# A change to a kernel

A Trainium2 kernel in Tile. Each change is traced through the code before it is run; then its result is given, and at the end why.

## The inputs

From the reference program:

~~~python
kernel_name = 'mk_sandwich_d2_jaxref_r8_1cc07a'
~~~

The reference program's inputs, by name, type and shape:

~~~text
L0_attn_hidden_states: float32 [4, 512, 512]
L0_attn_Wq: float32 [512, 512]
L0_attn_Wkv: float32 [512, 32]
L0_attn_Wo: float32 [512, 512]
L0_ffn_q_scales: float32 [512, 16]
L0_ffn_q_vals: int32 [512, 16, 32]
L0_ffn_bias: float32 [512]
L1_attn_Wq: float32 [4096, 512]
L1_attn_Wkr: float32 [512, 512]
L1_attn_Wdk: float32 [512, 512]
L1_attn_Wupk: float32 [512, 512]
L1_attn_Wupv: float32 [1024, 512]
L1_attn_Wo: float32 [512, 4096]
L1_ffn_w_gate: float32 [8, 170, 64]
L1_ffn_w_up: float32 [8, 170, 64]
L1_ffn_w_down: float32 [8, 64, 170]
~~~

## The kernel

This version passes the check below. Parts that the changes do not touch are left out, as marked.

~~~python
from contextlib import ExitStack, nullcontext
import numpy as np
import concourse.bass as bass
import concourse.tile as tile
from concourse import mybir
from concourse.masks import make_identity
F32 = mybir.dt.float32
F32R = mybir.dt.float32r
F16 = mybir.dt.float16
BF = mybir.dt.bfloat16
I32 = mybir.dt.int32
AF = mybir.ActivationFunctionType
ALU = mybir.AluOpType
AX = mybir.AxisListType
PSUM = bass.MemoryType.PSUM
DRAM = bass.MemoryType.DRAM
B, S, D = 4, 512, 512
NT = B * S // 128
KC = D // 128
# ... lines 20 to 32 left out
def f(ap):
    return ap.bitcast(F32)
class Ctx:
    pass
# ... lines 37 to 43 left out
    c.aps = aps
# ... lines 45 to 58 left out
    c.last_pow = nc.gpsimd.tensor_tensor(rs, ve, c.mhalf, ALU.pow)
# ... lines 60 to 65 left out
        for _ in range(n if self.fine else coarse):
            yield
hop = Hop()
def ln_gen(nc, c, pool, src, name="ln_nm"):
# ... lines 70 to 76 left out
    c.last_pow = nc.gpsimd.tensor_tensor(rs, ve, c.mhalf, ALU.pow)
# ... lines 78 to 82 left out
class Tok:
    def __init__(self, n):
        self.n = n
    def take(self):
        while self.n == 0:
            yield
        self.n -= 1
    def give(self):
        self.n += 1
class Bank:
    def __init__(self, pool, tag, tok):
        self.pool, self.tag, self.tok = pool, tag, tok
    def take(self, shape):
        yield from self.tok.take()
        return self.pool.tile(shape, F32, name=self.tag, tag=self.tag)
    def give(self):
        self.tok.give()
def transpose_gen(nc, c, bank, src, dst_h, dst_l):
    ps = yield from bank.take([128, KC, 128])
    for k in range(KC):
        nc.tensor.transpose(ps[:, k, :], src[:, bass.ts(k, 128)], c.ident)
    yield from hop(1)
    nc.scalar.copy(dst_h, ps)
    yield from hop(2)
    nc.vector.tensor_tensor(dst_l, ps, f(dst_h), ALU.subtract)
    bank.give()
    yield from hop(1, 1)
def mm3_gen(nc, ps, lh, ll, rh, rl, ks, hops=2, stop=True):
    n = len(ks)
    for j, k in enumerate(ks):
        nc.tensor.matmul(ps, lh(k), rh(k), start=(j == 0), stop=False)
        nc.tensor.matmul(ps, lh(k), rl(k), start=False, stop=False)
        nc.tensor.matmul(ps, ll(k), rh(k), start=False, stop=(stop and j == n - 1))
# ... lines 116 to 118 left out
def transpose_split(nc, c, ps_pool, src, dst_h, dst_l):
    ps = ps_pool.tile([128, KC, 128], F32, name="mm", tag="mm")
    for k in range(KC):
        nc.tensor.transpose(ps[:, k, :], src[:, bass.ts(k, 128)], c.ident)
    nc.scalar.copy(dst_h, ps)
    nc.vector.tensor_tensor(dst_l, ps, f(dst_h), ALU.subtract)
def mm3(nc, ps, lh, ll, rh, rl, ks):
    n = len(ks)
    for j, k in enumerate(ks):
        nc.tensor.matmul(ps, lh(k), rh(k), start=(j == 0), stop=False)
        nc.tensor.matmul(ps, lh(k), rl(k), start=False, stop=False)
        nc.tensor.matmul(ps, ll(k), rh(k), start=False, stop=(j == n - 1))
class Gens:
    def __init__(self):
        self.q = []
    def add(self, *gs):
        self.q += gs
    def step(self, n=1):
        for _ in range(n):
            if not self.q:
                return
            g = self.q.pop(0)
            try:
                next(g)
                self.q.append(g)
            except StopIteration:
                pass
    def drain(self):
        while self.q:
# ... lines 148 to 150 left out
class A1:
    def __init__(self, tc, nc, c, aps, o_d, xtp, wqp, P):
        self.tc, self.nc, self.c, self.aps, self.o_d = tc, nc, c, aps, o_d
        self.xtp, self.wqp = xtp, wqp
        self.qsp = [P(name="a1qs" + n, bufs=1, side="right") for n in "ab"]
# ... lines 156 to 160 left out
        self.kp = P(name="a1k", bufs=1)
        self.wp = P(name="a1w", bufs=1)
        self.tmp = P(name="a1tmp", bufs=2)
        self.qp = P(name="a1q", bufs=2)
        self.sm = P(name="a1sm", bufs=6)
        self.dp = P(name="a1d", bufs=16, space=DRAM)
        self.mmp = c.mmp
        self.psS = P(name="a1psS", bufs=3, space=PSUM)
        self.psT = P(name="a1psT", bufs=2, space=PSUM)
        self.psO = P(name="a1psO", bufs=1, space=PSUM)
        self.vx, self.ot = {}, {}
        self.projected = self.exped = self.maxed = self.fronted = self.turn = self.ended = 0
        self.queries = set()
        self.q_d = {}
    def load_x0(self):
        xs = self.op.tile([128, 4, D], F32, name="ot", tag="ot")
        for t in range(4):
            self.nc.sync.dma_start(xs[:, t], self.aps["x"][bass.ts(t, 128), :])
        return {t: xs[:, t] for t in range(4)}
    def raw_x(self, i):
        return self.tmp.tile([128, 512], F32, name="x", tag="x", bufs=2)
    def load_x(self, b, t):
        x = self.tmp.tile([128, D], F32, name="x", tag="x", bufs=2)
        self.nc.sync.dma_start(x, self.aps["x"][bass.ts(b * 4 + t, 128), :])
# ... lines 185 to 191 stand in the diff
        raw = self.pp.tile([128, KC, 128], F32, name="pe", tag="pe1")
        nc.scalar.dma_start(raw, r3(aps["a0_wk"]))
        self.raw = self.pp.tile([128, KC, 512], F32, name="pe", tag="pe0")
        for k in range(KC):
            nc.sync.dma_start(self.raw[:, k], r3(aps["a0_wq"])[:, k])
        nc.sync.dma_start(self.c.mask, aps["c_mask"])
        split(nc, self.wk_h, self.wk_l, raw, nc.vector)
    def setup_wq(self):
        for k in range(KC):
            last = split(self.nc, self.wq_h[:, k], self.wq_l[:, k], self.raw[:, k], self.nc.gpsimd)
        return last
    def setup_consts(self):
        nc, aps, wp = self.nc, self.aps, self.wp
# ... lines 205 to 211 stand in the diff
            self.KS.append(k)
            return last
        last = ks(0)
        with self.tc.issue_after(last.ins):
            for m in range(4):
                q = self.qsp[m // 2].tile([128, 4, 512], F32R, name=f"QS{m}")
                nc.gpsimd.dma_start(q[48:64], aps["c_qs"][0, m])
                nc.gpsimd.dma_start(q[112:128], aps["c_qs"][1, m])
# ... lines 220 to 226 stand in the diff
        if x is None:
            x = {}
            for t in range(2):
                x[t] = self.load_x(b, t)
            yield from hop(8)
        while self.projected < 4 * b:
            yield
        xt_h = self.xtp.tile([128, KC, S], F32R, name="xt_h", tag="xt_h")
        xt_l = self.xtp.tile([128, KC, S], F32R, name="xt_l", tag="xt_l")
        self.xt = xt_h, xt_l
        for t in range(4):
            rs, nm = yield from ln_gen(nc, c, self.sm, x[t])
            xn = self.tmp.tile([128, D], F32, name="xn", tag="xn", bufs=3)
            if 1 and b > 0:
                nc.scalar.activation(xn, x[t], AF.Identity, bias=nm, scale=rs)
            else:
                ln_apply(nc, xn, x[t], rs, nm)
            if t + 2 not in x and t < 2:
                x[t + 2] = self.load_x(b, t + 2)
            yield from hop(2)
# ... lines 247 to 253 stand in the diff
            yield from tok.take()
            ps = mmp.tile([128, S], F32, name="mm", tag="mm")
        yield from mm3_gen(nc, ps, lambda k: self.wk_h[:, k], lambda k: self.wk_l[:, k],
                           lambda k: xt_h[:, k], lambda k: xt_l[:, k], range(KC))
        vt = self.qp.tile([32, S], F32, name="vt", tag="ql")
        nc.scalar.copy(vt, ps[32:64])
        yield
        for two in range(2):
            o = 64 * two
            ks = self.KS[b][:, two]
            nc.scalar.activation(ks[o:o + 48], ps[o:o + 48], AF.Copy, scale=0.25)
            yield from hop(3)
            nc.vector.scalar_tensor_tensor(
                ks[o + 32:o + 48], ps[o + 32:o + 48], 0.25, f(ks[o + 32:o + 48]),
                ALU.mult, ALU.subtract)
            yield
        if spare:
            psv = self.psT.tile([128, 4, 32], F32, name="ptv", tag="pt")
        else:
            tok.give()
            yield from tok.take()
            psv = mmp.tile([128, 4, 32], F32, name="mmv", tag="mm")
        for t in range(4):
            nc.tensor.transpose(psv[:, t], vt[:, bass.ts(t, 128)], c.ident[:32, :32])
# ... lines 278 to 281 left out
        if not spare:
            tok.give()
        self.vx[b] = vx
    def qproj(self, b, m):
        nc = self.nc
        while self.fronted <= b:
            yield
        xt_h, xt_l = self.xt
        yield from self.tok.take()
        ps = self.mmp.tile([128, S], F32, name="mm", tag="mm")
        yield from mm3_gen(nc, ps, lambda k: self.wq_h[:, k, bass.ts(m, 128)],
                           lambda k: self.wq_l[:, k, bass.ts(m, 128)],
                           lambda k: xt_h[:, k], lambda k: xt_l[:, k], range(KC))
        self.projected += 1
        qh = self.qp.tile([128, S], F32R, name="qh", tag="qh")
        nc.scalar.copy(qh, ps)
        yield from hop(2)
        ql = self.qp.tile([128, S], F32R, name="ql", tag="ql")
        nc.vector.tensor_tensor(ql, ps, f(qh), ALU.subtract)
        self.tok.give()
        dh = self.dp.tile([128, S], F32, name="qh_d", tag="qh_d")
        nc.sync.dma_start(dh, f(qh))
        dl = self.dp.tile([128, S], F32, name="ql_d", tag="ql_d")
        nc.sync.dma_start(dl, f(ql))
        self.q_d[b, m] = dh, dl
    def qload(self, b, m):
        nc = self.nc
        while (b, m) not in self.q_d:
            yield
        dh, dl = self.q_d.pop((b, m))
        while self.exped < 32 * (b - 1) + 8 * m + 8:
# ... lines 313 to 315 left out
        for two in range(2):
# ... lines 317 to 320 left out
            if b > 0:
                nc.sync.dma_start(f(self.QS[m][o + 58:o + 59]), self.zero)
        for two in range(2):
            o = 64 * two
            last = nc.sync.dma_start(f(self.QS[m][o + 16:o + 32]), vl[two])
        if m == 3 or b > 0:
            self.c.anchor = last
        self.queries.add((b, m))
    def max_tile(self, b, m, j, q):
        nc = self.nc
        two, pr = j // 4, j % 4
        ks = self.KS[b]
        if j == 0 and q == 0:
            assert (b, m) in self.queries
            self.mn = self.sm.tile([128, 8, 4], F32, name="mn", tag="mn", bufs=2)
        ps = self.psS.tile([128, 512], F32, name="ps", tag="ps")
        qs = self.QS[m][:, pr]
        todo = []
        if q == 0 and j < 4:
            p = ps[:, 256:512].rearrange("p (i t) -> p i t", i=2)
            nc.tensor.matmul(p, qs[:, :128], ks[:, :, :128], start=True, stop=True)
            todo += [(j, 0, p[:, 0]), (j + 4, 0, p[:, 1])]
        qb = q + 1
        p = ps[:, :128 * (qb + 1)]
        nc.tensor.matmul(p, qs[:, bass.ts(qb, 128)], ks[:, two, :128 * (qb + 1)], start=True, stop=True)
        for jj, qb, p in todo + [(j, qb, p)]:
            nk = 128 * (qb + 1)
            jk = self.jp.tile([128, 512], BF, name="jk", tag="jk")
            nc.vector.tensor_tensor_reduce(
                out=jk[:, :nk], in0=p, in1=self.c.mask[:, 384 - 128 * qb:512],
                scale=-1.0, scalar=3e38, op0=ALU.add, op1=ALU.min,
# ... lines 352 to 364 stand in the diff
        self.maxed += 8
    def exp_tile(self, v, q):
        nc, c = self.nc, self.c
        b, m, two, kb = v // 32, v // 8 % 4, v // 4 % 2, v % 4
        qb = kb + q
        if qb > 3:
            return
        ks = self.KS[b][:, two]
        if qb == 3:
            self.exped = v + 1
# ... lines 375 to 378 left out
        if self.u >= 32 * B + 2 and self.turn < 3:
            ps = self.psS.tile([128, 512], F32, name="ps", tag="ps").rearrange("p (h t) -> p h t", h=4)
        else:
            ps = self.psT.tile([128, 4, 128], F32, name="pt", tag="pt")
        nc.tensor.matmul(ps, ks[:, bass.ts(kb, 128)], self.QS[m][:, :, bass.ts(qb, 128)],
                         start=True, stop=True)
        e = self.pe[v][:, :, bass.ts(q, 128)]
# ... lines 386 to 389 left out
    def pv(self, v):
        nc = self.nc
        b, m, two, kb = v // 32, v // 8 % 4, v // 4 % 2, v % 4
        pe = self.pe.pop(v)
        if kb == 0:
            self.po = self.psO.tile([128, S], F32, name="po", tag="po")
        po = self.po
        for hh in range(4):
            nc.tensor.matmul(po[32 * hh:32 * hh + 32, 128 * kb:512], self.vx[b][:, kb, :],
                             pe[:, hh], start=(kb == 0), stop=(kb == 3),
                             tile_position=(0, 32 * hh))
        if kb == 3:
            self.gens.append(self.o_piece(b, m, two, po))
    def o_piece(self, b, m, two, po):
        nc = self.nc
        oxt = self.ox.tile([128, S], F32, name="oxt", tag="oxt")
        nc.scalar.copy(oxt, po)
        yield from hop(2)
        if m == 0 and two == 0:
            self.ot[b] = self.op.tile([128, 4, D], F32, name="ot", tag="ot")
        ot = self.ot[b]
        yield from self.tok.take()
        ps = self.mmp.tile([128, 4, 4, 32], F32, name="mm", tag="mm")
        for t in range(4):
            nc.tensor.transpose(ps[:, t].rearrange("p a b -> p (a b)"), oxt[:, bass.ts(t, 128)], self.c.ident)
        yield
        ri = self.sm.tile([128, 4, 4, 1], F32, name="ri", tag="ri")
        nc.vector.reciprocal(ri, ps[:, :, :, 16:17])
        g = m * 2 + two
        nc.vector.tensor_tensor(
            ot[:, :, bass.ts(g, 64)].rearrange("p t (h d) -> p t h d", d=16),
            ps[:, :, :, 0:16], ri.to_broadcast([128, 4, 4, 16]), ALU.mult)
        self.tok.give()
        if g == 7 and b < B - 1:
# ... lines 424 to 430 stand in the diff
        self.tok = Tok(2)
        self.bank = Bank(self.mmp, "mm", self.tok)
        x = self.load_x0()
        self.setup()
        fr = self.front(0, x)
        while True:
            n = self.c.__dict__.get("last_pow")
            next(fr)
            self.npow = getattr(self, "npow", 0) + (self.c.__dict__.get("last_pow") is not n)
            if self.npow == 4:
                break
        with self.tc.issue_after(self.c.last_pow.ins):
            last = self.setup_wq()
        with self.tc.issue_after(last.ins if 0 else self.c.last_pow.ins):
# ... lines 445 to 454 stand in the diff
        for b in range(1, B):
            yield from self.front(b, None)
            for m in range(4):
                yield from self.qproj(b, m)
    def loads(self):
        for b in range(1, B):
            for m in range(4):
                yield from self.qload(b, m)
# ... lines 463 to 468 left out
    def run(self, extra):
        LAG = 12
        total = 32 * B
        self.gens += [self.projections(), self.loads()]
        for u in range(total + LAG + 1):
# ... lines 474 to 478 left out
            for s in range(4):
                if s == 0 and j == 0:
                    mn = self.mn
                if s == 1 and j == 0 and 0 < u <= total:
                    self.gens.append(self.max_end((i - 1) % 4, mn))
# ... lines 484 to 491 left out
                        self.pv(v - 2)
                        self.pv(v - 1)
                self.slot()
        while self.gens:
            self.slot()
class A2:
    def __init__(self, tc, nc, c, aps, a1, o_d, x2_d, xt_d, v_d, wk_d, wv_d, P):
        self.tc, self.nc, self.c, self.aps, self.a1 = tc, nc, c, aps, a1
# ... lines 500 to 515 stand in the diff
    def products(self):
        nc, aps, wp, tok = self.nc, self.aps, self.wp, self.tok
# ... lines 518 to 524 stand in the diff
        yield from load(wd, lambda k: aps["a1_wdk"][bass.ts(k, 128), :])
        for cb in range(3):
            up = [wp.tile([128, KC, 512], F32R, name="up_" + e, tag="w0_" + e) for e in "hl"]
# ... lines 528 to 534 stand in the diff
                yield from mm3_gen(nc, ps, lambda k: wd[0][:, k, bass.ts(i, 128)],
                                   lambda k: wd[1][:, k, bass.ts(i, 128)],
                                   lambda k: up[0][:, k], lambda k: up[1][:, k], range(KC))
                if cb > 0:
                    h, l = self.hl()
                    nc.scalar.copy(h, ps)
                    yield from hop(2)
                    nc.vector.tensor_tensor(l, ps, f(h), ALU.subtract)
                    tok.give()
                    for e, t in enumerate((h, l)):
# ... lines 545 to 547 left out
                for q in range(2):
                    h, l = self.hl()
                    hv, lv = (t.rearrange("p (g a k r) -> p g a k r", g=4, a=2, k=2) for t in (h, l))
                    for kind, src in enumerate((raw, ps)):
                        sv = src[:, bass.ts(q, 256)].rearrange("p (g a r) -> p g a r", g=4, a=2)
                        nc.scalar.copy(hv[:, :, :, kind, :], sv)
                        yield from hop(1)
                        nc.vector.tensor_tensor(lv[:, :, :, kind, :], sv, f(hv[:, :, :, kind, :]),
                                                ALU.subtract)
                    for e, t in enumerate((h, l)):
                        nc.sync.dma_start(
                            self.wk_d[e][4 * q:4 * q + 4, :, i, :].rearrange("g p d -> p g d"),
                            f(t.rearrange("p (g d) -> p g d", g=4)))
                    yield
                tok.give()
    def weights(self):
        yield from self.products()
        yield from self.setup()
        self.ready = True
    def load_wv(self):
        a1 = self.a1
        while a1.projected < 4 * B:
            yield
        wv = []
        for hf, pool in enumerate((a1.xtp, a1.wqp)):
            pair = []
            for e in range(2):
                tag = ("xt_", "wq_")[hf] + "hl"[e]
                t = pool.tile([128, KC, 512], F32R, name="wv_" + "hl"[e], tag=tag)
                self.nc.sync.dma_start(f(t), self.wv_d[e][hf])
                pair.append(t)
                yield
            wv.append(pair)
        self.wv = wv
    def setup(self):
# ... lines 583 to 711 stand in the diff
            yield
        for hf in range(2):
            wh, wl = self.wv[hf]
# ... lines 715 to 721 stand in the diff
            bank.give()
            for i, e in enumerate((h, l)):
# ... lines 724 to 736 stand in the diff
    r = tmp.tile([128, S], F32, name="rp_b", tag="rp_b")
    nc.vector.tensor_tensor(r[0:64], ps[64:128], sin[0:64], ALU.mult)
    nc.vector.tensor_tensor(r[64:128], ps[0:64], sin[64:128], ALU.mult)
    eng.tensor_tensor(a, a, r, ALU.add)
    nc.scalar.copy(dst_h, a)
    eng.tensor_tensor(dst_l, a, f(dst_h), ALU.subtract)
def phase_b(tc, nc, c, aps, xt_d, wk_d, v_d, acc, xp, P, tern, tail):
    if True:
        tmp = P(name="bt", bufs=1)
# ... lines 746 to 755 left out
        sm = P(name="bsm", bufs=8)
        psS = P(name="bS", bufs=3, space=PSUM)
        psT = P(name="bT", bufs=2, space=PSUM)
        psO = P(name="bO", bufs=1, space=PSUM)
        mmp = c.mmp
        W = {}
        X = {}
# ... lines 763 to 765 left out
        def load_w(which, g, j):
            h = 4 * g + j
            pool = wqp if which == "q" else wop
            src = aps["a1_wq"][h] if which == "q" else aps["a1_wo"][h]
            wh = pool.tile([128, 512], F32R, name="w_h", tag="w_h")
            wl = pool.tile([128, 512], F32R, name="w_l", tag="w_l")
            nc.gpsimd.dma_start(wh, src)
            raw = raws.tile([128, 512], F32, name="raw", tag="raw")
            nc.sync.dma_start(raw, src)
            nc.gpsimd.tensor_tensor(wl, raw, f(wh), ALU.subtract)
            W[which, h] = wh, wl
        def load_x(u):
            b = u % 4
            xh = xp["h"].tile([128, KC, S], F32R, name="xh", tag="xh")
            xl = xp["l"].tile([128, KC, S], F32R, name="xl", tag="xl")
            nc.sync.dma_start(f(xh), xt_d[0][b])
            last = nc.sync.dma_start(f(xl), xt_d[1][b])
            X[u] = xh, xl
            return last
        def load_kv(u):
            g, b = u // 4, u % 4
            ts = []
            for i, nm in enumerate(("vh", "vl")):
                t = kvp.tile([128, 4, 128], F32R, name=nm, tag=nm)
                nc.sync.dma_start(f(t), v_d[i][b][g])
                ts.append(t)
            KV[u] = ts
        def load_wk(g):
            W["k", g] = []
            for i, nm in enumerate(("wk_h", "wk_l")):
                t = wkp.tile([128, 512], F32R, name=nm, tag=nm)
                nc.sync.dma_start(f(t), wk_d[i][g])
                W["k", g].append(t)
        def kproj(u):
            wh, wl = W["k", u // 4]
            xh, xl = X[u]
            ps = mmp.tile([128, S], F32, name="mm", tag="mm")
# ... lines 803 to 807 left out
        def qproj(u, j):
            h = 4 * (u // 4) + j
            wh, wl = W["q", h]
            xh, xl = X[u]
            ps = mmp.tile([128, S], F32, name="mm", tag="mm")
            mm3(nc, ps, lambda k: wh[:, bass.ts(k, 128)], lambda k: wl[:, bass.ts(k, 128)],
                lambda k: xh[:, k], lambda k: xl[:, k], range(KC))
            qh = qp.tile([128, S], F32R, name="qh", tag="qh")
            ql = qp.tile([128, S], F32R, name="ql", tag="ql")
            rope(nc, tmp, qh, ql, ps, cosq, sinq, nc.vector if u < 1 else nc.gpsimd)
            Q[u, j] = qh, ql
        PS = {}
        def score(u, qb, j):
# ... lines 821 to 823 left out
            ps = psS.tile([128, 512], F32, name="ps", tag="ps")
            qs = bass.ts(qb, 128)
            s = sp.tile([128, 512], F32, name="s", tag="s")
            mn = sm.tile([128, 1], F32, name="mn", tag="mn")
            if qb == 0:
                hl = ps.rearrange("p (i t) -> p i t", i=4)[:, 0:2]
# ... lines 830 to 847 left out
        O = {}
        PT = {}
        def trans(u, qb, kb):
            pt = psT.tile([128, 4, 128], F32, name="pt", tag="pt")
# ... lines 852 to 858 left out
        def pv(u, qb, kb):
# ... lines 860 to 862 left out
                O[u, qb] = psO.tile([128, 4, 128], F32, name="po", tag="po")
            po = O[u, qb]
# ... lines 865 to 876 left out
            y = mmp.tile([128, D], F32, name="mm", tag="mm")
# ... lines 878 to 885 left out
        first = xp["h"].tile([128, 4, 512], F32, name="first", tag="xh")
# ... lines 887 to 894 left out
        for j in range(4):
            wh, wl = (wqp.tile([128, 512], F32R, name="w_" + e, tag="w_" + e) for e in "hl")
# ... lines 897 to 899 left out
        for j in range(4):
            qproj(0, j)
        for j in range(4):
            load_w("o", 0, j)
        tern.after = load_x(1).ins
        load_kv(1)
        expand = tern.expand()
        pvq = []
        tg = None
        for p in range(NU * 16 + 12):
# ... lines 910 to 921 left out
            if u >= NU - 1 and p >= 16 * NU - 16:
                if tg is None:
# ... lines 924 to 927 left out
            if j == 1 and u + 1 < NU:
                qproj(u + 1, qb)
# ... lines 930 to 935 left out
            todo, pvq = pvq, []
            G1 = G - 1
            if 0 <= G1 < NU * 4 and j <= G1 % 4:
                trans(G1 // 4, G1 % 4, j)
                pvq.append((G1 // 4, G1 % 4, j))
            for t in todo:
                pv(*t)
            G2 = G - 2
            if j == 3 and 0 <= G2 < NU * 4:
                oproj(G2 // 4, G2 % 4)
        for _ in tg:
            pass
HF = 1360
OT = 11
# ... lines 950 to 983 stand in the diff
            v = self.src[i].rearrange("s p e -> s (p e)").rearrange("s (j a b) -> s j a b", j=8, a=n_in)
            for ii in range(8):
                for k in range(8):
                    sg = SIGN[k ^ ii, ii, k]
                    with self.tc.issue_after(self.after):
                        self.nc.sync.dma_start(
                            self.m_d[i][n_in * ii:n_in * ii + n_in, n_out * k:n_out * k + n_out],
                            v[0 if sg > 0 else 1, k ^ ii])
                    yield
class C:
    def __init__(self, tc, nc, c, aps, acc, x2_d, m_d, sc, out, xp, P):
        self.nc, self.c, self.acc, self.x2_d, self.m_d, self.sc, self.out = nc, c, acc, x2_d, m_d, sc, out
        self.xp = xp
        self.ft = P(name="cft", bufs=1, side="right")
        self.sm = P(name="csm", bufs=3, side="right")
        self.X = {}
    def front(self, b):
        mmp = self.c.mmp
        nc, c, sm = self.nc, self.c, self.sm
        xh = self.xp["h"].tile([128, KC, S], F32R, name="xh", tag="xh")
        xl = self.xp["l"].tile([128, KC, S], F32R, name="xl", tag="xl")
        bank = Bank(mmp, "mm", Tok(1))
        for t in range(4):
            x = self.ft.tile([128, D], F32, name="x", tag="x")
            nc.sync.dma_start(x, self.x2_d[bass.ts(b * 4 + t, 128), :])
            a = self.acc[:, b * 4 + t]
            rs, nm = yield from ln_gen(nc, c, sm, a)
            tt = self.ft.tile([128, D], F32, name="an_t", tag="an_t")
            nc.scalar.activation(tt, a, AF.Identity, bias=nm, scale=rs)
            nc.gpsimd.tensor_tensor(a, tt, x, ALU.add)
            yield from hop(2)
            rs, nm = yield from ln_gen(nc, c, sm, a)
            xn = self.ft.tile([128, D], F32, name="xn", tag="xn")
            ln_apply(nc, xn, a, rs, nm)
            yield from hop(1)
            ts = bass.ts(t, 128)
            yield from transpose_gen(nc, c, bank, xn, xh[:, :, ts], xl[:, :, ts])
        self.X[b] = xh, xl
    def run(self, P):
        nc, c, sc, sm = self.nc, self.c, self.sc, self.sm
        wp = P(name="cw", bufs=1)
        tmp = P(name="ct", bufs=2)
# ... lines 1026 to 1028 left out
        su = sm.tile([128, 1], F32, name="su", bufs=1)
        nc.vector.tensor_tensor(su, sc[:, 1:2], sc[:, 2:3], ALU.mult)
        W = {}
        for o in range(OT):
            r = min(128, HF - 128 * o)
            for i, nm in enumerate(("wg", "wu")):
                t = wp.tile([128, KC, 128], F32R, name=f"{nm}{o}")
# ... lines 1036 to 1038 left out
        for o in range(OT):
            r = min(128, HF - 128 * o)
            t = wp.tile([128, D], F32R, name=f"wd{o}")
            nc.sync.dma_start(f(t[:r]), self.m_d[2][128 * o:128 * o + r, :])
            wd.append(t)
        def gateup(b, o):
            xh, xl = self.X[b]
            r = min(128, HF - 128 * o)
            pss = []
            for i in range(2):
# ... lines 1049 to 1053 left out
                pss.append(ps)
            sl = tmp.tile([128, S], F32, name="sl", tag="sl")
            nc.scalar.activation(sl[:r], pss[0][:r], AF.Silu, scale=sc[:r, 0:1])
            hf = tmp.tile([128, S], F32, name="hf", tag="hf")
            nc.vector.scalar_tensor_tensor(hf[:r], pss[1][:r], su[:r], sl[:r], ALU.mult, ALU.mult)
            hh = hp.tile([128, S], F32R, name=f"hh{o}")
            hl = hp.tile([128, S], F32R, name=f"hl{o}")
            nc.scalar.copy(hh[:r], hf[:r])
            nc.vector.tensor_tensor(hl[:r], hf[:r], f(hh[:r]), ALU.subtract)
            return hh, hl
        def down(b, t, hs):
            ps = (c.mmp, dnp)[t % 2].tile([128, D], F32, name="mm", tag="mm")
            for o in range(OT):
                r = min(128, HF - 128 * o)
                hh, hl = hs[o]
                nc.tensor.matmul(ps, hh[:r, bass.ts(t, 128)], wd[o][:r], start=(o == 0), stop=False)
                nc.tensor.matmul(ps, hl[:r, bass.ts(t, 128)], wd[o][:r], start=False, stop=(o == OT - 1))
            rs, nm = ln_small(nc, c, sm, ps)
            x4 = tmp.tile([128, D], F32, name="x4", tag="x4")
            if b * 4 + t < NT - 1:
                nc.scalar.activation(x4, ps, AF.Identity, bias=nm, scale=rs)
                nc.gpsimd.tensor_tensor(x4, x4, self.acc[:, b * 4 + t], ALU.add)
                nc.sync.dma_start(self.out[bass.ts(b * 4 + t, 128), :], x4)
                return
            for h, q in enumerate((nc.sync, nc.scalar)):
                cs = bass.ts(h, 256)
                nc.scalar.activation(x4[:, cs], ps[:, cs], AF.Identity, bias=nm, scale=rs)
                nc.vector.tensor_tensor(x4[:, cs], x4[:, cs], self.acc[:, b * 4 + t, cs], ALU.add)
                q.dma_start(self.out[bass.ts(b * 4 + t, 128), cs], x4[:, cs])
        for b in range(B):
            fr = self.front(b + 1) if b + 1 < B else iter(())
            hs = []
            for o in range(OT):
                hs.append(gateup(b, o))
                for _ in range(5):
                    next(fr, None)
            for _ in fr:
                pass
            for t in range(4):
                down(b, t, hs)
def mega(tc, nc, aps, out):
    with ExitStack() as top:
        def pools(es):
            def P(**k):
                if k.get("space") is not DRAM:
                    k["reuse_waits"] = "tile"
                return es.enter_context(tc.tile_pool(**k))
            return P
        P = pools(top)
        cp = P(name="const", bufs=1)
        dp = P(name="dram", bufs=1, space=DRAM)
        c = make_consts(tc, nc, cp, aps)
        c.mmp = P(name="mm", bufs=2, space=PSUM)
        sc = cp.tile([128, 3], F32, name="sc")
        x2_d = dp.tile([B * S, D], F32, name="x2_d")
        o_d = [dp.tile([S, D], F32, name=f"o_d{b}") for b in range(B)]
        xt_d = [[dp.tile([128, KC, S], F32, name=f"xt{i}{b}") for b in range(B)] for i in range(2)]
        v_d = [[dp.tile([8, 128, 4, 128], F32, name=f"v{i}{b}") for b in range(B)] for i in range(2)]
        wk_d = [dp.tile([8, 128, KC, 128], F32, name=f"wk_d{i}") for i in range(2)]
        wv_d = [[dp.tile([128, KC, 512], F32, name=f"wv_d{i}{hf}") for hf in range(2)] for i in range(2)]
        m_d = [dp.tile([512, HF] if i < 2 else [HF, 512], F32, name=f"m_d{i}") for i in range(3)]
        tern = Tern(tc, nc, aps, m_d, sc)
        with ExitStack() as e1:
            P1 = pools(e1)
# ... lines 1118 to 1129 stand in the diff
            acc = P3(name="acc", bufs=1, side="right").tile([128, NT, D], F32, name="acc")
            xp = {e: P3(name="x" + e, bufs=2, side="right") for e in "hl"}
            pc = C(tc, nc, c, aps, acc, x2_d, m_d, sc, out, xp, P3)
            with ExitStack() as eb:
                phase_b(tc, nc, c, aps, xt_d, wk_d, v_d, acc, xp, pools(eb), tern,
                        pc.front(0))
            with ExitStack() as ec:
                pc.run(pools(ec))
def rne12(x):
# ... lines 1139 to 1141 left out
def shape_consts():
# ... lines 1143 to 1151 left out
    qs = np.zeros((32, 16, 512), np.float32)
    for qb in range(4):
        on = (t // 128 == qb)
        qs[:, 2 * qb] = sh[:, None] * on
        qs[:, 2 * qb + 1] = slo[:, None] * on
    aq = (-sl[:, None].astype(np.float64) * (t % 128 - 64)[None, :])
    ah = rne12(aq.astype(np.float32))
    qs[:, 8] = ah
    qs[:, 9] = (aq - ah).astype(np.float32)
    for qb in range(4):
        qs[:, 11 + qb] = np.where((t // 128 == qb) & (t % 128 < 64), NEG, 0.0)
    inv = (1.0 / 10000.0 ** (np.arange(0, 128, 2, dtype=np.float32) / 128)).astype(np.float32)
    fr = np.outer(np.arange(512, dtype=np.float32), inv).astype(np.float32)
    cos, sin = np.cos(fr).T.astype(np.float32), np.sin(fr).T.astype(np.float32)
    sc = np.float32(1.0) / np.sqrt(np.float32(128))
    c["c_cosq"] = np.concatenate([cos, cos]) * sc
    c["c_sinq"] = np.concatenate([-sin, sin]) * sc
    one, zero = np.ones_like(cos[:32]), np.zeros_like(cos[:32])
    c["c_cosk"] = np.concatenate([cos[:32], one] * 2)
    c["c_sink"] = np.concatenate([-sin[:32], zero, sin[:32], zero])
    c["c_qs"] = np.ascontiguousarray(qs.reshape(4, 4, 2, 16, 512).transpose(2, 0, 3, 1, 4))
# ... lines 1173 to 1180 left out
def layout(inp):
# ... lines 1182 to 1184 left out
    a["x"] = C(g["L0_attn_hidden_states"].reshape(B * S, D))
# ... lines 1186 to 1207 left out
def kernel(**inputs):
# ... lines 1209 to 1212 left out
    aps = {n: nc.dram_tensor("in_" + n, a.shape, mybir.dt.from_np(a.dtype), kind="ExternalInput").ap()
# ... lines 1214 to 1219 left out
~~~

## The check

Each version is built for the chip and then run in the instruction-level simulator with its race detector on. The run must end, and the outputs must be finite and agree with the reference within bounds. A version can fail by a data race, a semaphore race, a deadlock, NaN or inf, wrong values, a read of memory that it has not written, or a refusal by the build. The simulator fills memory that was never written with NaN and refuses most reads of bytes that still belong to an earlier tile. Tile gives a tile its slot at its first write; tiles of one tag take their slots in the order in which the code first writes them, while other ready work may be reordered; a deadlock over slots is found when the kernel is built.

## Change 1, to the kernel above

~~~diff
--- before.py
+++ after.py
@@ -185,7 +185,7 @@
         return x
     def setup(self):
         nc, aps, P = self.nc, self.aps, self.wqp
-        self.wk_h = self.wp.tile([128, KC, 128], F32R, name="wk_h")
+        self.wk_h = self.wp.tile([128, KC, 128], F32R, name="wk_h", tag="wk_h")
         self.wk_l = self.wp.tile([128, KC, 128], F32R, name="wk_l")
         self.wq_h = P.tile([128, KC, 512], F32R, name="wq_h", tag="wq_h")
         self.wq_l = P.tile([128, KC, 512], F32R, name="wq_l", tag="wq_l")
@@ -205,7 +205,7 @@
         self.KS = []
         self.QS = []
         def ks(i):
-            k = (self.kp if i == B - 1 else wp).tile([128, 2, 512], F32R, name=f"KS{i}")
+            k = (self.kp if i == B - 1 else wp).tile([128, 2, 512], F32R, name=f"KS{i}", tag=f"KS{i}")
             nc.gpsimd.memset(f(k), 0.0)
             for two in range(2):
                 last = nc.gpsimd.dma_start(k[48 + 64 * two:64 + 64 * two, two], aps["c_ks"])
@@ -220,7 +220,7 @@
                 self.QS.append(q)
             for i in range(1, B):
                 ks(i)
-            self.zero = f(self.KS[0][64:68, 0, :])
+            self.zero = f(self.KS[B - 1][64:68, 0, :])
     def front(self, b, x):
         nc, c = self.nc, self.c
         mmp, tok = self.mmp, self.tok
@@ -247,7 +247,9 @@
             ts = bass.ts(t, 128)
             yield from transpose_gen(nc, c, self.bank, xn, xt_h[:, :, ts], xt_l[:, :, ts])
         self.fronted = b + 1
-        spare = b == 0 and 1
+        spare = b == 0
+        if spare:
+            yield from self.qproj(0, 0)
         if spare:
             ps = self.psO.tile([128, S], F32, name="po", tag="po")
         else:
@@ -352,13 +354,11 @@
                 accum_out=self.mn[:, jj, qb:qb + 1])
     def max_end(self, m, mn):
         nc = self.nc
-        yield from self.tok.take()
-        pm = self.mmp.tile([32, 128], F32, name="mm", tag="mm")
+        pm = self.psS.tile([32, 128], F32, name="ps", tag="ps")
         nc.tensor.transpose(pm, mn.rearrange("p a b -> p (a b)"), self.c.ident)
         yield
         mt = self.sm.tile([32, 128], F32R, name="mt", tag="mt", bufs=2)
         nc.scalar.copy(mt, pm)
-        self.tok.give()
         for two in range(2):
             r = 64 * two + 58
             nc.scalar.dma_start(f(self.QS[m][r:r + 1]), f(mt[16 * two:16 * two + 16]))
@@ -424,7 +424,7 @@
             nc.gpsimd.dma_start(self.o_d[b].rearrange("(t p) d -> p t d", p=128), ot)
         if g == 7:
             self.ended = b + 1
-    def begin(self, tern):
+    def begin(self):
         self.gens = []
         self.mn = None
         self.pe = {}
@@ -445,10 +445,10 @@
             self.setup_consts()
         for _ in fr:
             pass
-        tern()
         for m in range(4):
-            for _ in self.qproj(0, m):
-                pass
+            if m > 0:
+                for _ in self.qproj(0, m):
+                    pass
             for _ in self.qload(0, m):
                 pass
     def projections(self):
@@ -500,16 +500,14 @@
         self.o_d, self.x2_d, self.xt_d, self.v_d = o_d, x2_d, xt_d, v_d
         self.wk_d, self.wv_d = wk_d, wv_d
         self.wp = P(name="a2w", bufs=1)
-        self.tmp = P(name="a2tmp", bufs=2)
-        self.op = P(name="a2o", bufs=2)
+        self.tmp = P(name="a2tmp", bufs=4)
+        self.op = P(name="a2o", bufs=3)
         self.sm = P(name="a2sm", bufs=6)
         self.mmp = c.mmp
         self.tok = a1.tok
-        self.ld = Tok(1)
-        self.th = Tok(2)
+        self.pairs = Tok(3)
         self.wv = None
         self.ready = False
-        self.late = None
     def hl(self):
         return (self.a1.qp.tile([128, 512], F32R, name="e_h", tag="qh"),
                 self.a1.qp.tile([128, 512], F32R, name="e_l", tag="ql"))
@@ -518,7 +516,7 @@
         wd = [wp.tile([128, KC, 512], F32R, name="wd_" + e, tag="wo_" + e) for e in "hl"]
         def load(dst, src):
             for k in range(KC):
-                raw = self.tmp.tile([128, 512], F32, name="raw", tag="x1", bufs=2)
+                raw = self.tmp.tile([128, 512], F32, name="raw", tag="A")
                 nc.sync.dma_start(raw, src(k))
                 yield from hop(8)
                 split(nc, dst[0][:, k], dst[1][:, k], raw, nc.gpsimd)
@@ -528,7 +526,7 @@
             yield from load(up, lambda k: aps["a1_wup"][bass.ts(k, 128), bass.ts(cb, 512)])
             for i in range(KC):
                 if cb == 0:
-                    raw = self.tmp.tile([128, 512], F32, name="kr", tag="xn", bufs=3)
+                    raw = self.tmp.tile([128, 512], F32, name="kr", tag="B")
                     nc.sync.dma_start(raw, aps["a1_wkr"][bass.ts(i, 128), :])
                 yield from tok.take()
                 ps = self.mmp.tile([128, 512], F32, name="mm", tag="mm")
@@ -583,129 +581,86 @@
         nc, c, aps, wp = self.nc, self.c, self.aps, self.wp
         self.b0 = wp.tile([2, 512], F32R, name="b0")
         self.one = wp.tile([2, 128], F32R, name="one")
-        raw = self.tmp.tile([2, 512], F32, name="x2", tag="x2", bufs=2)
+        raw = self.tmp.tile([2, 512], F32, name="x2", tag="A")
         for i in range(2):
             nc.sync.dma_start(raw[i:i + 1], aps["f0_b"])
         nc.vector.tensor_scalar(self.one, c.ident[0:2], 0.0, 1.0, ALU.mult, ALU.add)
         yield from hop(8)
-        hi = self.tmp.tile([2, 512], F32R, name="b0h", tag="x2", bufs=2)
+        hi = self.tmp.tile([2, 512], F32R, name="b0h", tag="A")
         split(nc, hi, self.b0, raw, nc.gpsimd)
         nc.scalar.copy(self.b0[0:1], f(hi[0:1]))
         self.wo_h = wp.tile([128, KC, 512], F32R, name="wo_h", tag="wo_h")
         self.wo_l = wp.tile([128, KC, 512], F32R, name="wo_l", tag="wo_l")
         for k in range(KC):
-            raw = self.tmp.tile([128, 512], F32, name="xn1", tag="xn", bufs=3)
+            raw = self.tmp.tile([128, 512], F32, name="xn1", tag="B")
             nc.sync.dma_start(raw, r3(aps["a0_wo"])[:, k])
             yield from hop(6)
             split(nc, self.wo_h[:, k], self.wo_l[:, k], raw, nc.gpsimd)
         self.w0_h = wp.tile([128, KC, 512], F32R, name="w0_h", tag="w0_h")
         self.w0_l = wp.tile([128, KC, 512], F32R, name="w0_l", tag="w0_l")
         for k in range(KC):
-            qv = self.tmp.tile([128, 512], I32, name="x1", tag="x1", bufs=2)
+            qv = self.tmp.tile([128, 512], I32, name="x1", tag="A")
             nc.sync.dma_start(qv, aps["f0_q"][bass.ts(k, 128), :])
-            qs = self.tmp.tile([128, 512], F32, name="xn1", tag="xn", bufs=3)
+            qs = self.tmp.tile([128, 512], F32, name="xn1", tag="B")
             nc.sync.dma_start(qs, aps["f0_s"][bass.ts(k, 128), :])
             yield from hop(6)
-            w = self.tmp.tile([128, 512], F32, name="x2", tag="x2", bufs=2)
+            w = self.tmp.tile([128, 512], F32, name="x2", tag="A")
             nc.vector.scalar_tensor_tensor(w, qv, -128.0, qs, ALU.add, ALU.mult)
             yield from hop(2)
             split(nc, self.w0_h[:, k], self.w0_l[:, k], w, nc.gpsimd)
-    def add_norm(self, y, x, bank, o, new_xn):
+    def add_norm(self, y, x, bank, o, xn):
         nc, c = self.nc, self.c
         rs, shift = yield from ln_gen(nc, c, self.sm, y, "shift")
-        o = o()
         nc.vector.scalar_tensor_tensor(o, y, rs, x, ALU.mult, ALU.add)
         bank.give()
         yield from hop(6)
         rs, nm = yield from ln_gen(nc, c, self.sm, o)
-        xn = new_xn()
         nc.scalar.activation(xn, o, AF.Identity, bias=nm, scale=rs)
         yield from hop(2, 4)
-        return o, xn, shift
-    def room(self, b, t):
-        a1 = self.a1
-        new = lambda tag, bufs: lambda name=tag: self.tmp.tile([128, D], F32, name=name, tag=tag, bufs=bufs)
-        r = Ctx()
-        if b < B - 1:
-            r.bank = a1.bank
-            r.xr, r.x1, r.x2 = new("xr", 2), new("x1", 2), new("x2", 2)
-            r.n1 = r.n2 = new("xn", 3)
-            r.th = self.th
-            def pair(name):
-                yield from self.th.take()
-                return (self.op.tile([128, KC, 128], F32R, name=name + "h", tag="oth"),
-                        self.op.tile([128, KC, 128], F32R, name=name + "l", tag="otl"))
-            r.pair = pair
-            r.hl = lambda hf: self.hl()
-            return r
-        pool, tag = ((self.mmp, "mm"), (a1.psT, "pt"), (a1.psT, "pt"), (a1.psO, "po"))[t]
-        r.bank = Bank(pool, tag, Tok(1))
-        own = (new("xr", 2), new("x2", 2))[t // 2]("late_a"), (new("x1", 2), new("xn", 3))[t // 2]("late_b")
-        r.xr = r.n1 = r.x2 = lambda: own[0]
-        r.x1 = r.n2 = lambda: own[1]
-        if self.late is None:
-            self.late = Tok(1)
-            self.spare = new("xn", 3)("late_h"), new("po_ot", 1)("late_l")
-        held = []
-        def pair(name):
-            while self.th.n == 0 and self.late.n == 0:
-                yield
-            r.th = self.th if self.th.n else self.late
-            yield from r.th.take()
-            if r.th is self.th:
-                th, tl = (self.op.tile([128, KC, 128], F32R, name=name + e, tag="ot" + e) for e in "hl")
-            else:
-                th, tl = (e.bitcast(F32R).rearrange("p (k d) -> p k d", k=KC) for e in self.spare)
-            held[:] = th, tl
-            return th, tl
-        r.pair = pair
-        r.hl = lambda hf: ([e.rearrange("p k d -> p (k d)") for e in held] if hf
-                           else [e.bitcast(F32R) for e in own])
-        return r
+        return shift
+    def pair(self):
+        yield from self.pairs.take()
+        return [self.op.tile([128, KC, 128], F32R, name="p" + e, tag="p" + e) for e in "hl"]
     def post(self, b, t):
-        nc, c = self.nc, self.c
+        nc, c, a1 = self.nc, self.c, self.a1
         T = b * 4 + t
         last = b == B - 1
-        if not last:
-            yield from self.ld.take()
-        while not self.ready or self.a1.ended <= b:
-            yield
-        r = self.room(b, t)
-        bank = r.bank
+        while not self.ready or a1.ended <= b:
+            yield
         if last:
-            ot = self.a1.ot[b][:, t]
-            xr = r.xr()
-            nc.sync.dma_start(xr, self.aps["x"][bass.ts(T, 128), :])
+            pool, tag = ((self.mmp, "mm"), (a1.psT, "pt"), (a1.psT, "pt"), (a1.psO, "po"))[t]
+            bank = Bank(pool, tag, Tok(1))
         else:
-            ot = self.tmp.tile([128, D], F32, name="po_ot", tag="po_ot", bufs=1)
+            bank = a1.bank
+        x, y1 = (self.tmp.tile([128, D], F32, name=n, tag=n) for n in "AB")
+        out = nc.sync if last else nc.gpsimd
+        out.dma_start(x, self.aps["x"][bass.ts(T, 128), :])
+        if last:
+            ot = a1.ot[b][:, t]
+        else:
+            ot = y1
             nc.gpsimd.dma_start(ot, self.o_d[b][bass.ts(t, 128), :])
-            xr = r.xr()
-            with self.tc.issue_after(c.last_pow.ins):
-                nc.gpsimd.dma_start(xr, self.aps["x"][bass.ts(T, 128), :])
             yield from hop(10, 1)
-        th, tl = yield from r.pair("ot")
+        th, tl = yield from self.pair()
         yield from transpose_gen(nc, c, bank, ot, th, tl)
         y = yield from bank.take([128, D])
         yield from mm3_gen(nc, y, lambda k: th[:, k], lambda k: tl[:, k],
                            lambda k: self.wo_h[:, k], lambda k: self.wo_l[:, k], range(KC))
-        r.th.give()
-        x1, xn, s1 = yield from self.add_norm(y, xr, bank, r.x1, r.n1)
-        if not last:
-            self.ld.give()
-        th, tl = yield from r.pair("x1")
-        yield from transpose_gen(nc, c, bank, xn, th, tl)
+        self.pairs.give()
+        s1 = yield from self.add_norm(y, x, bank, y1, x)
+        th, tl = yield from self.pair()
+        yield from transpose_gen(nc, c, bank, x, th, tl)
         y = yield from bank.take([128, D])
         yield from mm3_gen(nc, y, lambda k: th[:, k], lambda k: tl[:, k],
                            lambda k: self.w0_h[:, k], lambda k: self.w0_l[:, k], range(KC), stop=False)
         nc.tensor.matmul(y, self.one, self.b0, start=False, stop=True)
-        r.th.give()
-        x2, xn, s2 = yield from self.add_norm(y, x1, bank, r.x2, r.n2)
-        out = nc.sync if last else nc.gpsimd
-        xh, xl = yield from r.pair("x2")
-        yield from transpose_gen(nc, c, bank, xn, xh, xl)
+        self.pairs.give()
+        s2 = yield from self.add_norm(y, y1, bank, x, y1)
+        xh, xl = yield from self.pair()
+        yield from transpose_gen(nc, c, bank, y1, xh, xl)
         nc.gpsimd.tensor_tensor(s2, s1, s2, ALU.add)
-        nc.gpsimd.tensor_scalar(x2, x2, s2, None, ALU.add)
-        out.dma_start(self.x2_d[bass.ts(T, 128), :], x2)
+        nc.gpsimd.tensor_scalar(x, x, s2, None, ALU.add)
+        out.dma_start(self.x2_d[bass.ts(T, 128), :], x)
         for i, e in enumerate((xh, xl)):
             out.dma_start(self.xt_d[i][b][:, :, bass.ts(t, 128)], f(e))
         while self.wv is None:
@@ -715,7 +670,8 @@
             ps = yield from bank.take([128, 512])
             yield from mm3_gen(nc, ps, lambda k: xh[:, k], lambda k: xl[:, k],
                                lambda k: wh[:, k], lambda k: wl[:, k], range(KC))
-            h, l = r.hl(hf)
+            h, l = (e.rearrange("p k d -> p (k d)") for e in (xh, xl)) if hf else (
+                e.bitcast(F32R) for e in (y1, x))
             nc.scalar.copy(h, ps)
             yield from hop(2)
             nc.vector.tensor_tensor(l, ps, f(h), ALU.subtract)
@@ -724,13 +680,12 @@
                 nc.sync.dma_start(
                     self.v_d[i][b][4 * hf:4 * hf + 4, :, t, :].rearrange("g p d -> p g d"),
                     f(e.rearrange("p (g d) -> p g d", g=4)))
-        r.th.give()
+        self.pairs.give()
     def posts(self):
-        todo = [(b, t) for b in range(B - 1) for t in range(4)]
-        def stream():
-            while todo:
-                yield from self.post(*todo.pop(0))
-        return [stream(), stream()] + [self.post(B - 1, t) for t in range(4)]
+        def stream(t):
+            for b in range(B):
+                yield from self.post(b, t)
+        return [stream(t) for t in range(4)]
 def rope(nc, tmp, dst_h, dst_l, ps, cos, sin, eng):
     a = tmp.tile([128, S], F32, name="rp_a", tag="rp_a")
     nc.vector.tensor_tensor(a, ps, cos, ALU.mult)
@@ -950,34 +905,45 @@
 class Tern:
     def __init__(self, tc, nc, aps, m_d, sc):
         self.tc, self.nc, self.aps, self.m_d, self.sc = tc, nc, aps, m_d, sc
-        self.src, self.codes = [], []
-    def compute(self, tp, dp, psp):
-        nc, sc = self.nc, self.sc
-        ones = tp.tile([128, 128], F32, name="ones")
+        self.src = []
+    def make(self, a1, dp):
+        nc, sc, wp = self.nc, self.sc, a1.wp
+        while a1.exped < 96:
+            yield
+        small = lambda name, n=1: a1.sm.tile([128, n], F32, name=name, tag=name, bufs=1)
+        ones = f(wp.tile([128, KC, 128], F32R, name="ones", tag="wk_h")[:, 0])
         nc.vector.memset(ones, 1.0)
+        tile_ = lambda name, i: wp.tile([128, 2, 512], F32R, name=name, tag=f"KS{i}").rearrange(
+            "p a b -> p (a b)")[:, :680]
         for i, nm in enumerate(("f1_g", "f1_u", "f1_d")):
-            w = tp.tile([128, 680], F32, name="tw", tag="tw", bufs=3)
+            w = f(tile_("tw", 0))
             nc.sync.dma_start(w, self.aps[nm])
-            ab = tp.tile([128, 680], F32, name="tab", tag="tab", bufs=3)
-            s1 = tp.tile([128, 1], F32, name="s1", tag="s1", bufs=3)
+            yield from hop(8)
+            ab = f(tile_("tab", 1))
+            s1 = small("s1")
             nc.scalar.activation(ab, w, AF.Abs, accum_out=s1)
-            ps = psp.tile([128, 1], F32, name="ps", tag="ps")
+            yield from hop(3)
+            yield from a1.tok.take()
+            ps = a1.mmp.tile([128, 1], F32, name="mm", tag="mm")
             nc.tensor.matmul(ps, ones, s1, start=True, stop=True)
+            yield from hop(1)
             nc.vector.tensor_scalar(sc[:, i:i + 1], ps, 1.0 / (128 * 680), None, ALU.mult)
-            hs = tp.tile([128, 1], F32, name="hs", tag="hs", bufs=3)
+            a1.tok.give()
+            hs, nh = small("hs"), small("nh")
             nc.vector.tensor_scalar(hs, sc[:, i:i + 1], 0.5, None, ALU.mult)
-            nh = tp.tile([128, 1], F32, name="nh", tag="nh", bufs=3)
             nc.vector.tensor_scalar(nh, sc[:, i:i + 1], -0.5, None, ALU.mult)
+            yield
             nc.vector.tensor_scalar(ab, w, hs, None, ALU.is_gt)
-            tpm = tp.tile([128, 2, 680], F32R, name="tpm", tag="tpm", bufs=3)
-            nc.vector.scalar_tensor_tensor(tpm[:, 1], w, nh, ab, ALU.is_lt, ALU.subtract)
-            nc.vector.tensor_scalar(tpm[:, 0], f(tpm[:, 1]), -1.0, None, ALU.mult)
+            yield
+            neg = tile_("tneg", 2)
+            nc.vector.scalar_tensor_tensor(neg, w, nh, ab, ALU.is_lt, ALU.subtract)
+            yield
+            pos = tile_("tpos", 0)
+            nc.vector.tensor_scalar(pos, f(neg), -1.0, None, ALU.mult)
             self.src.append(dp.tile([2, 128, 680], F32, name=f"t_d{i}"))
-            self.codes.append(tpm)
-    def store(self, c):
-        for src, tpm in zip(self.src, self.codes):
-            with self.tc.issue_after(c.anchor.ins):
-                self.nc.sync.dma_start(src.rearrange("s p e -> p s e"), f(tpm))
+            for k, t in enumerate((pos, neg)):
+                nc.sync.dma_start(self.src[i][k], f(t))
+            yield
     def expand(self):
         for i in range(3):
             n_in, n_out = (64, 170) if i < 2 else (170, 64)
@@ -1118,12 +1084,10 @@
             xtp = P1(name="xt", bufs=1, side="right")
             wqp = P1(name="wq", bufs=1, side="right")
             a1 = A1(tc, nc, c, aps, o_d, xtp, wqp, P1)
-            with ExitStack() as et:
-                tp = pools(et)(name="tern", bufs=1, side="right")
-                a1.begin(lambda: tern.compute(tp, dp, a1.psS))
-                tern.store(c)
+            a1.begin()
             a2 = A2(tc, nc, c, aps, a1, o_d, x2_d, xt_d, v_d, wk_d, wv_d, P1)
-            start = {4: [a2.weights()], 5: [a2.load_wv()], 6: a2.posts()}
+            start = {12: [a2.weights()], 13: [a2.load_wv()], 14: a2.posts(),
+                     108: [tern.make(a1, dp)]}
             a1.run(lambda u: start.get(u, []))
         with ExitStack() as e3:
             P3 = pools(e3)
~~~

### Trace

1. Hunks in order.
 - `wk_h` and `KS{i}` get explicit tags.
 - `self.zero` moves from KS[0] to KS[B-1], rows 64:68, half 0.
 - `front(0)` runs `qproj(0, 0)` before the K projection; `begin` loses `tern()` and skips m=0.
 - `max_end` takes its PSUM tile from `psS`/"ps" without a token.
 - A2: `tmp` has tags A, B with bufs=4; `op` has ph, pl with bufs=3; `pairs = Tok(3)`; `ld`, `th`, `late` and `room` go.
 - `post` recycles x and y1 in place; `posts` returns four streams, each running b=0..3.
 - `Tern.make` replaces `compute`/`store`, using tags wk_h, KS0, KS1, KS2 and one "mm" bank; start times become 12, 13, 14, 108.

2. Is the moved zero source really zero? `nc.gpsimd.memset(f(k), 0.0)` clears KS3. The `ks` DMA for two=0 writes rows 48:64, and `front(3)` with two=0 writes rows 0:48. Rows 64:68 of half 0 stay zero. KS3 lives in `kp`, whose slot Tern never takes, so the read for b>0 is sound.

3. Does `qproj(0, 0)` run before `wq_h` is written? `begin` steps `fr` until the fourth `last_pow`, then calls `setup_wq`. After that pow, t=3 still has `transpose_gen`, whose last line `yield from hop(1, 1)` yields in either mode, before `self.fronted = b + 1`. The break precedes `qproj`. Inside it, `fronted` is 1 > 0, `self.xt` is set, and the token is given back. `projected` becomes 1, then 4 after m=1..3. `q_d[0, 0]` exists for `qload(0, 0)`.

4. Can `pm` in `psS` block? It occupies one of three one-bank slots, is written by a transpose that needs only `mn`, and is freed by `nc.scalar.copy(mt, pm)`. That copy needs no later "ps" tile. A later ps merely waits; the chain ends.

5. Tern's reused slots. `make` starts at u=108 and waits for `exped >= 96`, which is batches 0 to 2. KS0 readers are batch 0 and long emitted; `wk_h` is last read by `front(3)`, which precedes `(3, 0) in self.queries`, asserted at u=96. Trip i=0: w in KS0, ab in KS1, neg in KS2, then pos in KS0, after neg was w's last reader. Trip i=1: w waits for pos's store. Trip i=2 is the same. Each tile is 1024 elements, 680 used. `src[i][0]` is pos and `[1]` neg, as in the removed `tpm`. `ones` is memset before the matmul and `s1` comes from `accum_out`; both are fp32.

6. In-place reuse in `post`. For b<3, y1 holds ot, is transposed, then becomes x1; x becomes xn, is transposed, then becomes x2; y1 becomes xn again. h, l for hf=0 land in y1 and x after the transpose and the `x2_d` store; hf=1 lands in xh, xl after their last matmul and the `xt_d` store. All are accesses to tracked tiles, so Tile orders them. Values agree with the old path.

7. A and B slots: four streams, one A and one B each, four slots. A stream asks for the next pair only after its `v_d` stores are emitted. The weights use A and B only before `self.ready`. Space: tmp 8 × 2 KiB against the old 10 × 2 KiB, op 6 × 2 KiB against 4 × 2 KiB; equal sums.

8. Pair tokens: three for three slots. A holder of a pair then wants a bank; `pairs.give()` comes before each `add_norm`, so a holder of y never waits for a pair. No cycle through pairs.

9. The long-lived `shift` tiles. `ln_gen(nc, c, self.sm, y, "shift")` takes one from `sm`, a pool with `bufs=6`. Each post makes two: s1 in the first `add_norm`, s2 in the second. s1 lives until `nc.gpsimd.tensor_tensor(s2, s1, s2, ALU.add)`, after the third `transpose_gen`; s2 lives one operation longer. Earlier, two streams passing through `ld` needed at most four. Four streams now need up to eight. The lines of `ln_gen` that make the tile are left out; the name argument and the pool's bufs are what the print shows.

10. If the tag has the pool's six slots, is eight against six only a wait, or a cycle? In `add_norm` the shift tile and `scalar_tensor_tensor(o, y, rs, x, ...)` come before `bank.give()`. For b<3 all streams share `a1.bank`: two tokens, two slots. Take s1 of streams 0 to 3 (four slots) and s2 of streams 0 and 1 (six).
 Streams 0 and 1 give their banks and go through `hop(6)`, another `ln_gen`, `hop(2, 4)` and a pair before asking for a bank. Streams 2 and 3 meanwhile can take both tokens for the transpose, then for y, and emit s2 as the seventh and eighth shift tiles.

11. The suspected cycle by hand. With six slots, s2 of streams 2 and 3 wait for a release of s1 or s2 by stream 0 or 1. In the code that release comes after the third transpose of stream 0 or 1, whose "mm" tile needs one of the two slots. Those slots hold y of streams 2 and 3, read by the instruction that needs rs. Reordering ready work could still help. With only one stream blocked the second mm slot would still turn, so both must be caught.

12. Is that interleaving likely? With two tokens and four like streams, pairs of streams alternate stages: 0 and 1 hold banks, then 2 and 3 while 0 and 1 are in the tail of `add_norm`. If streams 2 and 3 hold y, stream 0 spins in `tok.take()` at least until one of them gives its token back. The `slot` lines are left out, and other users of "mm" and the third pair token stagger the streams, so this is probable and not certain.

13. The last batch: t=0..3 have separate banks except for slot sharing on "mm"; eight shift tiles there at most wait.

14. Weighing: the recycled slots, zero source, early projection and Tern values close. The remaining fault is likely the `shift` tag under four streams holding both mm slots, a slot cycle that the build would find. The forecast is a deadlock, with some room for a staggering that avoids it.

Verdict before the run: it deadlocks (chance of passing: 45 in 100).

### Result

The version produced NaN or inf.

~~~text
NonfiniteError: wv_d01_96 has 262144 nan elements, 100%
~~~

## Trying a fix

`wv_d01_96` is the DRAM tile `wv_d01`, that is `self.wv_d[0][1]`. Its 262144 elements are 128 x 4 x 512, so nothing had been written when it was read. `load_wv` reads it third, after both tiles of half 0. It waits only for `a1.projected < 4 * B` to end. The stores stand in `products()` under `cb > 0`; the left-out target is likely half `cb - 1`, so this one comes from `cb` 2. The change moves `a2.weights()` from 4 to 12, while `projections()` starts as before and can reach 16 first; the load is then emitted before its store, and Tile has no write to order it behind. A repair can tie the load to the end of `products()`. `self.ready` already records that, and every post needs it anyway, so the new start time can stay.

~~~diff
--- before.py
+++ after.py
@@ -565,5 +565,5 @@
     def load_wv(self):
         a1 = self.a1
-        while a1.projected < 4 * B:
+        while not self.ready or a1.projected < 4 * B:
             yield
         wv = []
~~~

`ready` is set after all `wv_d` stores are emitted, so all four loads follow them. `weights()` never waits for `wv`, so the added wait closes no ring, and it takes no space. The failing version got past the build, so the shift-tile cycle of steps 9 to 12 did not arise there; four later yields could still shift the post streams slightly. A value fault behind the NaN is the other risk. Passing is more likely than not. Chance of passing: 80 in 100.

The patched version passed the check.

The run bears out the missing order between `load_wv` and the `wv_d` stores; the patched version was not run on a chip. That `products()` holds these stores rests on left-out lines, which the forecast states flatly. The patch cures the fault but adds more order than needed: `ready` is set after `setup()`, so the four loads can no longer be emitted during `setup()`. A narrower mend is visible in `weights()`: a flag set between `yield from self.products()` and `yield from self.setup()`, with `load_wv` waiting for it, would order the loads behind the stores alone.

## Why change 1 failed

Tile derives dependencies from the order in which the code writes accesses, so a read emitted before its write depends on nothing.

Before the change only timing protected the loads: `weights` had its earlier start, and `max_end` took a token for its "mm" tile, which likely held projections back relative to `products`.

A chip would be harmed: the load would fetch whatever HBM held, and `v_d` would be wrong (not run).

The trace in hindsight. No step visited `load_wv`. Step 1 listed "start times become 12, 13, 14, 108" and no later step tested 12 and 13. Step 7 traced the weights only for slots A and B. That `wv_d` is filled before its load was assumed without checking.

Printed code showed enough to ask the question: `load_wv` reads `self.wv_d[e][hf]`, its gate counts projections alone, and no printed line joins that gate to `products`.

The ring of steps 10 to 12 did not form, so step 12 was wrong to call it probable. The message reports NaN in data, so the build had accepted the slots. The patched version keeps the four streams, `bufs=6` and the two "mm" slots and passed. The count of eight live shift tiles against six rested on an allocation in `ln_gen` that is not printed, and step 12 called the ring probable without establishing its interleaving. Step 9's figure of four for the old version counted only the two streams and left out the four last-batch posts, which made shift tiles as well. Step 14 and the verdict then took the ring as the one remaining fault.

To carry over. When a change alters the relative progress of a generator that writes a tile and one that reads it, by a moved start or by other use of shared tokens, check that a gate or the fixed order of the code still emits the writes before the read, since Tile orders a read only behind writes already emitted.
